# A change to a kernel

A Trainium2 kernel in Tile for eight cores. Each change is traced through the code before it is run; then its result is given, and at the end why.

## The inputs

From the reference program:

~~~python
kernel_name = 'mk_recurrent_d1_jaxref_r8_7e2ce8'
_drawn_inputs = setup_float32
def setup_float32(seed: int=0):
    np.random.seed(seed)
    _w = jnp.asarray
    def _L0_attn_setup():
        import jax, jax.numpy as jnp
        import numpy as np
        B, S, HID = (2, 256, 512)
        H, P, N, G, K = (128, 64, 128, 8, 4)
        INTER = H * P
        CONV_DIM = INTER + 2 * G * N
        CHUNK = 128
        EPS = 1e-05
        DT_MIN, DT_MAX = (0.0, 100.0)
        def _segsum(a):
            c = a.shape[-1]
            s = jnp.cumsum(a, axis=-1)
            diff = s[..., :, None] - s[..., None, :]
            mask = jnp.tril(jnp.ones((c, c), dtype=bool))
            return jnp.where(mask, diff, -jnp.inf)
        key = jax.random.key(0)
        ks = jax.random.split(key, 4)
        proj = INTER + CONV_DIM + H
        return {'x': jax.random.normal(ks[0], (B, S, HID), jnp.float32), 'in_proj_w': jax.random.normal(ks[1], (proj, HID), jnp.float32) * 0.02, 'conv_w': jax.random.normal(ks[2], (CONV_DIM, 1, K), jnp.float32) * 0.2, 'conv_b': jnp.zeros((CONV_DIM,), jnp.float32), 'dt_bias': jnp.ones((H,), jnp.float32), 'A_log': jnp.log(jnp.arange(1, H + 1, dtype=jnp.float32)), 'D': jnp.ones((H,), jnp.float32), 'norm_w': jnp.ones((INTER,), jnp.float32), 'out_proj_w': jax.random.normal(ks[3], (HID, INTER), jnp.float32) * 0.02}
    _L0_attn_in = _L0_attn_setup()
    def _L0_ffn_setup():
        import jax, jax.numpy as jnp
        import numpy as np
        D = 512
        F = 1376
        B, S = (4, 256)
        key = jax.random.key(0)
        k_x, k_g, k_u, k_d = jax.random.split(key, 4)
        scale = 0.02
        return {'x': jax.random.normal(k_x, (B, S, D), dtype=jnp.float32), 'W_gate': jax.random.normal(k_g, (F, D), dtype=jnp.float32) * scale, 'W_up': jax.random.normal(k_u, (F, D), dtype=jnp.float32) * scale, 'W_down': jax.random.normal(k_d, (D, F), dtype=jnp.float32) * scale}
    _L0_ffn_in = _L0_ffn_setup()
    _d = {'L0_attn_x': _L0_attn_in['x'], 'L0_attn_in_proj_w': _L0_attn_in['in_proj_w'], 'L0_attn_conv_w': _L0_attn_in['conv_w'], 'L0_attn_conv_b': _L0_attn_in['conv_b'], 'L0_attn_dt_bias': _L0_attn_in['dt_bias'], 'L0_attn_A_log': _L0_attn_in['A_log'], 'L0_attn_D': _L0_attn_in['D'], 'L0_attn_norm_w': _L0_attn_in['norm_w'], 'L0_attn_out_proj_w': _L0_attn_in['out_proj_w'], 'L0_ffn_W_gate': _L0_ffn_in['W_gate'], 'L0_ffn_W_up': _L0_ffn_in['W_up'], 'L0_ffn_W_down': _L0_ffn_in['W_down']}
    _x0 = _d['L0_attn_x']
    _d['L0_attn_x'] = jax.random.normal(jax.random.fold_in(jax.random.key(0), 1), (1, 1024, 512), dtype=_x0.dtype)
    del _x0
    return _d
def setup_float32(seed=0):
    import zlib
    import numpy as np
    out = dict(_drawn_inputs(seed))
    spreads = {'L0_attn_conv_b': (0.0, 0.1),
     'L0_attn_dt_bias': (1.0, 0.6),
     'L0_attn_D': (1.0, 0.6),
     'L0_attn_norm_w': (1.0, 0.6)}
    factors = {'L0_attn_A_log': 8.0}
    for name, (base, spread) in spreads.items():
        noise = np.random.default_rng([zlib.crc32(name.encode()), seed]).standard_normal(out[name].shape)
        drawn = base * np.exp(spread * noise) if base else spread * noise
        out[name] = jnp.asarray(drawn.astype(out[name].dtype))
    for name, factor in factors.items():
        out[name] = (out[name] * factor).astype(out[name].dtype)
    return out
def setup_inputs():
    return {k: jnp.asarray(v).astype(jnp.bfloat16) for k, v in setup_float32(0).items()}
~~~

## The kernel

This version passes the check below.

~~~python
import numpy as np
import ml_dtypes
from concourse import mybir
import concourse.bass as bass
from concourse.kernels.custom_comms.mesh import tile_mesh_allgather_device, tile_mesh_alltoall_device
F = mybir.dt.float32
B = mybir.dt.bfloat16
AF = mybir.ActivationFunctionType
OP = mybir.AluOpType
ET = mybir.EngineType
AX = mybir.AxisListType
ALL8 = ("core_a", "core_b", "hbm")
GROUP = [list(range(8))]
def input_shard_spec():
    return {
        "L0_attn_dt_bias": (ALL8,),
        "L0_attn_A_log": (ALL8,),
        "L0_attn_D": (ALL8,),
        "L0_attn_norm_w": (ALL8,),
        "L0_attn_out_proj_w": (None, ALL8),
        "L0_ffn_W_gate": (ALL8, None),
        "L0_ffn_W_up": (ALL8, None),
        "L0_ffn_W_down": (None, ALL8),
    }
def kernel(tc, ins, outs):
    nc = tc.nc
    v, s, q, pe, sp = nc.vector, nc.scalar, nc.gpsimd, nc.tensor, nc.sync
    x, w = ins["L0_attn_x"], ins["L0_attn_in_proj_w"]
    convw, convb = ins["L0_attn_conv_w"], ins["L0_attn_conv_b"]
    out = outs[0]
    def bcast(ap1d, n, parts):
        a = ap1d[:]
        return bass.AP(a.tensor, a.offset, [[0, parts], [1, n]])
    oh = np.zeros((128, 2048), np.float32)
    for b in (0, 64):
        for i in range(3):
            for h in range(16):
                oh[b + i * 16 + h, h * 128:(h + 1) * 128] = 1.0
    ident_d = nc.inline_tensor(np.eye(128, dtype=ml_dtypes.bfloat16), name="ident_c")
    tri_d = nc.inline_tensor(np.triu(np.ones((128, 128), np.float32)), name="tri_c")
    oh_d = nc.inline_tensor(oh.astype(ml_dtypes.bfloat16), name="onehot_c")
    with tc.sbuf_pool(name="const", bufs=1) as cp, tc.sbuf_pool(name="work", bufs=2) as wp, \
            tc.psum_pool(name="ps", bufs=1) as pp, \
            tc.manual_schedule(engines={ET.PE, ET.Activation, ET.DVE, ET.Pool, ET.SP}):
        def ipt():
            return pp.tile([128, 512], F, name="ip", tag="ip", bufs=2)
        def tpb():
            return pp.tile([128, 1024], B, name="tpb", tag="tp", bufs=2)
        def tpf():
            return pp.tile([128, 512], F, name="tpf", tag="tp", bufs=2)
        def big():
            return pp.tile([128, 1024], F, name="big", tag="big", bufs=2)
        s.preload_act_table_set("natural_log_exp_and_others")
        pid = sp.partition_id()
        xs = cp.tile([128, 8, 512], B, name="xs", tag="t8a")
        for i in range(4):
            sp.dma_start(out=xs[:, 2 * i:2 * i + 2, :],
                         in_=x[0, 256 * i:256 * i + 256, :].rearrange("(c p) d -> p c d", p=128))
        ident = cp.tile([128, 128], B, name="ident")
        sp.dma_start(out=ident[:], in_=ident_d[:, :])
        wfg = cp.tile([86, 2, 512], B, name="wfg")
        wfu = cp.tile([86, 2, 512], B, name="wfu")
        wfd = cp.tile([128, 4, 172], B, name="wfd")
        sp.dma_start(out=wfg[:], in_=ins["L0_ffn_W_gate"][:, :].rearrange("(i p) d -> p i d", p=86))
        wBT = cp.tile([128, 4, 128], B, name="wBT")
        wCT = cp.tile([128, 4, 128], B, name="wCT")
        wdtT = cp.tile([128, 4, 16], B, name="wdtT")
        whT = cp.tile([128, 4, 1024], B, name="whT", tag="t8b")
        wgT = cp.tile([128, 4, 1024], B, name="wgT")
        wo = cp.tile([128, 8, 512], B, name="wo")
        sp.dma_start_transpose(out=wBT[:], in_=w[bass.ds(pid * 128 + 16384, 128), :])
        sp.dma_start_transpose(out=wCT[:], in_=w[bass.ds(pid * 128 + 17408, 128), :])
        sp.dma_start_transpose(out=wdtT[:], in_=w[bass.ds(pid * 16 + 18432, 16), :])
        dtb = cp.tile([128, 16], B, name="dtb")
        al = cp.tile([128, 16], B, name="al")
        sp.dma_start(out=dtb[:], in_=bcast(ins["L0_attn_dt_bias"], 16, 128))
        sp.dma_start(out=al[:], in_=bcast(ins["L0_attn_A_log"], 16, 128))
        sp.dma_start_transpose(out=whT[:], in_=w[bass.ds(pid * 1024 + 8192, 1024), :])
        tri = cp.tile([128, 128], F, name="tri")
        sp.dma_start(out=tri[:], in_=tri_d[:, :])
        cwb = cp.tile([128, 10, 4], B, name="cwb")
        cbb = cp.tile([128, 10], B, name="cbb")
        for (t0, nt, mul, off) in ((0, 1, 128, 8192), (1, 1, 128, 9216), (2, 8, 1024, 0)):
            n = nt * 128
            sp.dma_start(out=cwb[:, t0:t0 + nt, :],
                         in_=convw[bass.ds(pid * mul + off, n), 0, :].rearrange("(t p) k -> p t k", p=128))
            sp.dma_start(out=cbb[:, t0:t0 + nt],
                         in_=convb[bass.ds(pid * mul + off, n)].rearrange("(t p) -> p t", p=128))
        sp.dma_start_transpose(out=wgT[:], in_=w[bass.ds(pid * 1024, 1024), :])
        R = cp.tile([128, 4, 2048], B, name="R", tag="t16")
        sp.dma_start(out=R[:, 0, :], in_=oh_d[:, :])
        sp.dma_start(out=wfu[:], in_=ins["L0_ffn_W_up"][:, :].rearrange("(i p) d -> p i d", p=86))
        sp.dma_start(out=wfd[:], in_=ins["L0_ffn_W_down"][:, :].rearrange("(r p) f -> p r f", p=128))
        Db = cp.tile([128, 8], B, name="Db")
        Da = ins["L0_attn_D"][:]
        for two in range(2):
            sp.dma_start(out=Db[64 * two:64 * two + 64, :],
                         in_=bass.AP(Da.tensor, Da.offset + two, [[0, 64], [2, 8]]))
        nwb = cp.tile([128, 8], B, name="nwb")
        sp.dma_start(out=nwb[:], in_=ins["L0_attn_norm_w"][:].rearrange("(t p) -> p t", p=128))
        sp.dma_start_transpose(out=wo[:], in_=ins["L0_attn_out_proj_w"][:, :])
        xcol = cp.tile([128, 8, 64], B, name="xcol")
        sp.dma_start(out=xcol[:], in_=x[0, :, bass.ds(pid * 64, 64)].rearrange("(c p) f -> p c f", p=128))
        eps = cp.tile([128, 1], F, name="eps")
        q.memset(eps[:], 1e-5)
        mhalf = cp.tile([128, 1], F, name="mhalf")
        q.memset(mhalf[:], -0.5)
        onesf = cp.tile([128, 128], F, name="onesf")
        q.memset(onesf[:], 1.0)
        ones1 = cp.tile([128, 1], B, name="ones1")
        q.memset(ones1[:], 1.0)
        L = cp.tile([128, 4, 128], B, name="L")
        sp3 = cp.tile([128, 4, 2, 64], B, name="sp3")
        q.memset(sp3[:], -1.0)
        raw = cp.tile([128, 10, 516], B, name="raw")
        q.memset(raw[:, :, 0:4], 0.0)
        st = cp.tile([128, 8, 6], F, name="st")
        mv = cp.tile([128, 8, 2], F, name="mv")
        lnv = cp.tile([128, 8], F, name="lnv")
        rstd = cp.tile([128, 8], F, name="rstd")
        xnT = cp.tile([128, 4, 1024], B, name="xnT")
        wgfT = cp.tile([128, 4, 172], B, name="wgfT")
        wufT = cp.tile([128, 4, 172], B, name="wufT")
        wdfT = cp.tile([86, 2, 512], B, name="wdfT")
        def stats(c):
            v.bn_stats(out=st[:, c, :], in_=xs[:, c, :])
        def aggr(hf):
            for c in range(4 * hf, 4 * hf + 4):
                v.bn_aggr(out=mv[:, c, :], in_=st[:, c, :])
            sl = slice(4 * hf, 4 * hf + 4)
            s.activation(lnv[:, sl], mv[:, sl, 1], AF.Ln, bias=eps[:, 0:1])
            s.activation(rstd[:, sl], lnv[:, sl], AF.Exp, scale=-0.5)
        def norm(c):
            v.tensor_scalar(xs[:, c, :], xs[:, c, :], mv[:, c, 0:1], rstd[:, c:c + 1], OP.subtract, OP.mult)
        def xpose(c):
            pt = tpb()
            for k in range(4):
                pe.transpose(pt[:, k * 128:(k + 1) * 128], xs[:, c, k * 128:(k + 1) * 128], ident[:])
            s.copy(xnT[:, :, c * 128:(c + 1) * 128], pt[:, 0:512].rearrange("p (k t) -> p k t", k=4))
        def ffn_wT(src, dst, cpy):
            p = tpb()
            for k in range(4):
                for i in range(2):
                    pe.transpose(p[:, k * 172 + i * 86:k * 172 + i * 86 + 86], src[:, i, k * 128:(k + 1) * 128],
                                 ident[0:86, 0:86])
            cpy(dst[:], p[:, 0:688].rearrange("p (k f) -> p k f", k=4))
        for c in range(4):
            stats(c)
        aggr(0)
        stats(4)
        stats(5)
        ffn_wT(wfg, wgfT, s.copy)
        for c in range(4):
            norm(c)
            xpose(c)
        stats(6)
        stats(7)
        aggr(1)
        cw = cp.tile([128, 10, 4], F, name="cw")
        cb = cp.tile([128, 10], F, name="cb")
        hsT = cp.tile([128, 8, 1024], B, name="hsT")
        BT = cp.tile([128, 1024], B, name="BT")
        CT = cp.tile([128, 1024], B, name="CT")
        sg = cp.tile([128, 8, 1024], B, name="sg")
        def inproj(lw, m, hf):
            p = ipt()
            for k in range(4):
                pe.matmul(p[:], lw[:, k, m * 128:(m + 1) * 128], xnT[:, k, hf * 512:(hf + 1) * 512],
                          start=(k == 0), stop=(k == 3))
            return p
        def ip_raw(t, hf):
            lw, m = ((wBT, 0), (wCT, 0))[t] if t < 2 else (whT, t - 2)
            p = inproj(lw, m, hf)
            s.copy(raw[:, t, 4:516], p[:])
        def dst(t, hf):
            sl = slice(hf * 512, (hf + 1) * 512)
            return (BT[:, sl], CT[:, sl])[t] if t < 2 else hsT[:, t - 2, sl]
        def conv(t, hf):
            pr = []
            for k in range(4):
                a = wp.tile([128, 512], B, name=f"pr{k}", tag=f"pr{k}", bufs=2)
                v.tensor_scalar(a[:], raw[:, t, 1 + k:513 + k], cw[:, t, k:k + 1], None, OP.mult)
                pr.append(a)
            v.tensor_tensor(pr[1][:], pr[0][:], pr[1][:], OP.add)
            v.tensor_tensor(pr[2][:], pr[2][:], pr[3][:], OP.add)
            v.tensor_tensor(dst(t, hf), pr[1][:], pr[2][:], OP.add)
            if hf == 0:
                q.tensor_copy(raw[:, t, 0:4], raw[:, t, 512:516])
        def silu(t, hf):
            s.activation(dst(t, hf), dst(t, hf), AF.Silu, bias=cb[:, t:t + 1])
        def gate(m, hf):
            p = inproj(wgT, m, hf)
            s.activation(sg[:, m, hf * 512:(hf + 1) * 512], p[:], AF.Silu)
        ip_raw(0, 0)
        ip_raw(1, 0)
        for c in range(4, 8):
            norm(c)
            xpose(c)
        nA = cp.tile([128, 16], F, name="nA")
        s.activation(nA[:], al[:], AF.Exp)
        pd = tpf()
        for c in range(8):
            for k in range(4):
                pe.matmul(pd[:, c * 16:(c + 1) * 16], xnT[:, k, c * 128:(c + 1) * 128], wdtT[:, k, :],
                          start=(k == 0), stop=(k == 3))
        def bh(t):
            return t[:].unsqueeze(1).to_broadcast([128, 8, 16])
        def small(nm):
            return cp.tile([128, 8, 16], F, name=nm)
        z, za, e1, l1, dt, adt = (small(n) for n in ("z", "za", "e1", "l1", "dt", "adt"))
        v.tensor_tensor(z[:], pd[:, 0:128].rearrange("p (c h) -> p c h", h=16), bh(dtb), OP.add)
        v.scalar_tensor_tensor(za[:], z[:], -1.0, z[:], OP.mult, OP.min)
        ip_raw(2, 0)
        s.activation(e1[:], za[:], AF.Exp)
        s.activation(l1[:], e1[:], AF.Ln, bias=1.0)
        v.tensor_copy(cw[:], cwb[:])
        v.tensor_copy(cb[:], cbb[:])
        conv(0, 0)
        v.scalar_tensor_tensor(dt[:], z[:], 0.0, l1[:], OP.max, OP.add)
        v.tensor_scalar(dt[:], dt[:], 0.0, 100.0, OP.max, OP.min)
        v.tensor_tensor(adt[:], dt[:], bh(nA), OP.mult)
        ip_raw(3, 0)
        pa = tpf()
        adt2 = adt[:].rearrange("p c h -> p (c h)")
        pe.matmul(pa[:, 0:128], tri[:], adt2, start=True, stop=True)
        pe.matmul(pa[:, 128:256], onesf[:], adt2, start=True, stop=True)
        ac = cp.tile([128, 2, 8, 16], F, name="ac")
        v.tensor_copy(ac[:], pa[:, 0:256].rearrange("p (a c h) -> p a c h", a=2, c=8))
        A0, A1 = ac[:, 0, :, :], ac[:, 1, :, :]
        eA, cdec, dd, dcy = (small(n) for n in ("eA", "cdec", "dd", "dcy"))
        v.tensor_tensor(dd[:], A0, A1, OP.subtract)
        v.tensor_scalar(dd[:], dd[:], 0.0, None, OP.min)
        ip_raw(4, 0)
        s.activation(eA[:], A0, AF.Exp, scale=-1.0)
        s.activation(cdec[:], A1, AF.Exp, scale=-1.0)
        s.activation(dcy[:], dd[:], AF.Exp)
        r1, r2 = small("r1"), small("r2")
        def part(i):
            return sp3[:, :, :, i * 16:(i + 1) * 16]
        def cb4(a):
            return a.rearrange("p (c b) h -> p c b h", b=2)
        v.tensor_copy(part(0), cb4(A0))
        v.tensor_tensor(cb4(r1[:]), cb4(A0), part(0), OP.subtract)
        v.tensor_copy(part(1), cb4(r1[:]))
        v.tensor_tensor(cb4(r2[:]), cb4(r1[:]), part(1), OP.subtract)
        v.tensor_copy(part(2), cb4(r2[:]))
        ip_raw(5, 0)
        conv(1, 0)
        pl = tpb()
        for j in range(4):
            pe.transpose(pl[:, j * 128:(j + 1) * 128], sp3[:, j, :, :].rearrange("p b r -> p (b r)"), ident[:])
        v.tensor_copy(L[:], pl[:, 0:512].rearrange("p (j l) -> p j l", j=4))
        for j in range(1, 4):
            q.tensor_copy(R[:, j, :], R[:, 0, :])
        for j in range(4):
            for b in range(2):
                sp.dma_start(out=R[64 * b + 48:64 * b + 51, j, :].rearrange("i (h l) -> i h l", h=16),
                             in_=L[64 * b:64 * b + 48, j, :])
        ip_raw(6, 0)
        conv(2, 0)
        silu(0, 0)
        ip_raw(7, 0)
        silu(1, 0)
        conv(3, 0)
        ip_raw(8, 0)
        silu(2, 0)
        conv(4, 0)
        ip_raw(9, 0)
        silu(3, 0)
        conv(5, 0)
        gate(0, 0)
        gate(1, 0)
        silu(4, 0)
        conv(6, 0)
        gate(2, 0)
        gate(3, 0)
        silu(5, 0)
        conv(7, 0)
        gate(4, 0)
        silu(6, 0)
        gate(5, 0)
        conv(8, 0)
        gate(6, 0)
        silu(7, 0)
        gate(7, 0)
        conv(9, 0)
        hT = cp.tile([86, 2, 1024], B, name="hT")
        ffn_wT(wfu, wufT, v.tensor_copy)
        p = tpb()
        for r in range(4):
            for i in range(2):
                pe.transpose(p[0:86, i * 512 + r * 128:i * 512 + r * 128 + 128], wfd[:, r, i * 86:(i + 1) * 86], ident[:])
        v.tensor_copy(wdfT[:], p[0:86, :].rearrange("p (i d) -> p i d", i=2))
        first = True
        for hf in range(2):
            for i in range(2):
                pgate = ipt()
                for k in range(4):
                    pe.matmul(pgate[0:86, :], wgfT[:, k, i * 86:(i + 1) * 86], xnT[:, k, hf * 512:(hf + 1) * 512],
                              start=(k == 0), stop=(k == 3))
                fg = wp.tile([86, 512], B, name="fg", tag="fg", bufs=1)
                s.activation(fg[:], pgate[0:86, :], AF.Silu)
                pup = ipt()
                for k in range(4):
                    pe.matmul(pup[0:86, :], wufT[:, k, i * 86:(i + 1) * 86], xnT[:, k, hf * 512:(hf + 1) * 512],
                              start=(k == 0), stop=(k == 3))
                v.tensor_tensor(hT[:, i, hf * 512:(hf + 1) * 512], fg[:], pup[0:86, :], OP.mult)
                if first:
                    silu(8, 0)
                    first = False
        silu(9, 0)
        sendF = cp.tile([128, 8, 8, 64], B, name="sendF", tag="t8a")
        def ffn_down(c):
            pf = ipt()
            for i in range(2):
                pe.matmul(pf[:], hT[:, i, c * 128:(c + 1) * 128], wdfT[:, i, :], start=(i == 0), stop=(i == 1))
            s.copy(sendF[:, :, c, :], pf[:].rearrange("p (j f) -> p j f", j=8))
        E = {}
        def decay(j, u):
            ps = []
            for b in range(2):
                c = 2 * j + b
                if u == 0:
                    E[c] = wp.tile([128, 2048], B, name="E", tag="E", bufs=6)
                pb = ipt()
                pe.matmul(pb[:], L[64 * b:64 * b + 51, j, :], R[64 * b:64 * b + 51, j, u * 512:(u + 1) * 512],
                          start=True, stop=True)
                ps.append(pb)
            for b in range(2):
                s.activation(ps[b][:], ps[b][:], AF.Relu, scale=-1.0)
                s.activation(E[2 * j + b][:, u * 512:(u + 1) * 512], ps[b][:], AF.Exp, scale=-1.0)
        groups = [[0, 1, 2, 3], [4, 5, 6], [7]]
        where = {c: (gi, ci) for gi, g in enumerate(groups) for ci, c in enumerate(g)}
        sendS = [cp.tile([128, 8, len(g), 64], B, name=f"sendS{gi}") for gi, g in enumerate(groups)]
        dg = cp.tile([128, 8, 128], B, name="dg")
        T = {}
        def stA(c):
            sl = slice(c * 128, (c + 1) * 128)
            pt = tpb()
            for t in range(8):
                pe.transpose(pt[:, t * 128:(t + 1) * 128], hsT[:, t, sl], ident[:])
            xch = wp.tile([128, 16, 64], B, name="xch")
            T["xch", c] = xch
            v.tensor_tensor(xch[:], pt[:].rearrange("p (h e) -> p h e", h=16),
                            dt[:, c, :].unsqueeze(2).to_broadcast([128, 16, 64]), OP.mult)
            pg = tpf()
            pe.matmul(pg[:, 0:128], BT[:, sl], CT[:, sl], start=True, stop=True)
            G = wp.tile([128, 128], B, name="G")
            v.tensor_tensor(G[:], pg[:, 0:128], tri[:], OP.mult)
            if c < 7:
                xcd = wp.tile([128, 16, 64], B, name="xcd")
                T["xcd", c] = xcd
                q.tensor_tensor(xcd[:], xch[:], dcy[:, c, :].unsqueeze(2).to_broadcast([128, 16, 64]), OP.mult)
                pb = tpb()
                pe.transpose(pb[:, 0:128], BT[:, sl], ident[:])
                bt = wp.tile([128, 128], B, name="bt")
                T["bt", c] = bt
                s.copy(bt[:], pb[:, 0:128])
            M = E[c][:].rearrange("p (h l) -> p h l", h=16)
            v.tensor_tensor(M, M, G[:].unsqueeze(1).to_broadcast([128, 16, 128]), OP.mult)
        def stYo(c):
            sl = slice(c * 128, (c + 1) * 128)
            po = big()
            S = T.pop(("S", c))
            for j in range(2):
                pe.matmul(po[:, j * 512:(j + 1) * 512], CT[:, sl], S[:, j * 512:(j + 1) * 512], start=True, stop=True)
            yo = wp.tile([128, 1024], B, name="yo", bufs=1)
            T["yo", c] = yo
            v.tensor_tensor(yo[:].rearrange("p (h e) -> p h e", h=16), po[:].rearrange("p (h e) -> p h e", h=16),
                            eA[:, c, :].unsqueeze(2).to_broadcast([128, 16, 64]), OP.mult)
        def stS(c):
            pst = big()
            xf = T.pop(("xcd", c))[:].rearrange("p h e -> p (h e)")
            bt = T.pop(("bt", c))
            Sd = T.pop(("Sd", c), None)
            for j in range(2):
                o = slice(j * 512, (j + 1) * 512)
                pe.matmul(pst[:, o], bt[:], xf[:, o], start=True, stop=(Sd is None))
                if Sd is not None:
                    pe.matmul(pst[:, o], ident[:], Sd[:, o], start=False, stop=True)
            S = wp.tile([128, 1024], B, name="S")
            s.copy(S[:], pst[:])
            T["S", c + 1] = S
            if c < 6:
                Sd = wp.tile([128, 1024], B, name="Sd", bufs=1)
                q.tensor_tensor(Sd[:].rearrange("p (h e) -> p h e", h=16), S[:].rearrange("p (h e) -> p h e", h=16),
                                cdec[:, c + 1, :].unsqueeze(2).to_broadcast([128, 16, 64]), OP.mult)
                T["Sd", c + 1] = Sd
        def stY(c):
            sl = slice(c * 128, (c + 1) * 128)
            py = big()
            xch, Mt, yo = T.pop(("xch", c)), E.pop(c), T.pop(("yo", c), None)
            for t in range(8):
                o = slice(t * 128, (t + 1) * 128)
                for two in range(2):
                    h = 2 * t + two
                    pe.matmul(py[64 * two:64 * two + 64, o], xch[:, h, :], Mt[:, h * 128:(h + 1) * 128],
                              start=True, stop=False, skip_group_check=True)
                pe.matmul(py[:, o], dg[:, t, :], hsT[:, t, sl], start=False, stop=(yo is None), skip_group_check=True)
                if yo is not None:
                    pe.matmul(py[:, o], yo[:, o], ident[:], start=False, stop=True, skip_group_check=True)
            g = wp.tile([128, 8, 128], B, name="g")
            T["g", c] = g
            v.tensor_tensor(g[:], py[:].rearrange("p (t l) -> p t l", t=8), sg[:, :, sl], OP.mult)
            g2 = wp.tile([128, 8, 128], B, name="g2", bufs=1)
            T["g2", c] = g2
            if c < 7:
                q.tensor_tensor(g2[:], g[:], g[:], OP.mult)
            else:
                s.activation(g2[:], g[:], AF.Square)
        def stO(c):
            g, g2 = T.pop(("g", c)), T.pop(("g2", c))
            pq = tpf()
            for t in range(8):
                pe.matmul(pq[:, 0:1], g2[:, t, :], ones1[:], start=(t == 0), stop=(t == 7))
            vv = wp.tile([128, 1], F, name="vv")
            v.tensor_scalar(vv[:], pq[:, 0:1], 1.0 / 1024.0, 1e-5, OP.mult, OP.add)
            rr = wp.tile([128, 1], F, name="rr")
            q.tensor_tensor(rr[:], vv[:], mhalf[:, 0:1], OP.pow)
            pr = ipt()
            for t in range(8):
                pe.matmul(pr[:], g[:, t, :], wo[:, t, :], start=(t == 0), stop=(t == 7))
            gi, ci = where[c]
            s.activation(sendS[gi][:, :, ci, :], pr[:].rearrange("p (j f) -> p j f", j=8), AF.Copy, scale=rr[:, 0:1])
        def prep():
            nw = cp.tile([128, 8], F, name="nw")
            v.tensor_copy(nw[:], nwb[:])
            for t in range(8):
                v.tensor_scalar(wo[:, t, :], wo[:, t, :], nw[:, t:t + 1], None, OP.mult)
            Dc = cp.tile([128, 8], F, name="Dc")
            v.tensor_copy(Dc[:], Db[:])
            for t in range(8):
                v.tensor_scalar(dg[:, t, :], ident[:], Dc[:, t:t + 1], None, OP.mult)
        def exchange(gi):
            n = 64 * len(groups[gi])
            if "late" not in state:
                state["late"] = cp.tile([128, 8192], B, name="late", tag="t16")
            o = 512 * groups[gi][0]
            recv = state["late"][:, o:o + 8 * n].rearrange("p (r f) -> p r f", r=8)
            tile_mesh_alltoall_device(tc, recv, sendS[gi][:].rearrange("p j c f -> p j (c f)"),
                                      replica_groups=GROUP)
            return recv
        def finish(gi, recv):
            g = groups[gi]
            n = 64 * len(g)
            ss = cp.tile([128, n], F, name=f"ss{gi}")
            v.tensor_reduce(ss[:], recv.rearrange("p r f -> p f r"), AX.X, OP.add)
            v.tensor_tensor(ss[:], ss[:], sf[:, g[0] * 64:g[0] * 64 + n], OP.mult)
            fin = cp.tile([128, n], B, name=f"fin{gi}")
            v.tensor_tensor(fin[:], ss[:], xcol[:, g[0]:g[0] + len(g), :].rearrange("p c f -> p (c f)"), OP.add)
            o = 4096 + 512 * g[0]
            gath = state["late"][:, o:o + 8 * n].rearrange("p (r f) -> p r f", r=8)
            tile_mesh_allgather_device(tc, gath, fin[:], "R P F -> S P R F", replica_groups=GROUP)
            for ci, c in enumerate(g):
                sp.dma_start(out=out[0, c * 128:(c + 1) * 128, :].rearrange("p (r f) -> p r f", r=8),
                             in_=gath[:, :, ci * 64:(ci + 1) * 64])
        prep()
        for t in range(10):
            ip_raw(t, 1)
            if t % 2 == 1 and t < 8:
                decay(0, t // 2)
        for u in range(2):
            decay(1, u)
        conv(0, 1)
        stA(0)
        conv(1, 1)
        def slot(c, fill):
            if c + 1 < 8:
                stA(c + 1)
            fill(0)
            if c > 0:
                stYo(c)
            if c < 7:
                stS(c)
            fill(1)
            if c > 0:
                stO(c - 1)
            stY(c)
            fill(2)
        def fill0(k):
            if k == 0:
                decay(1, 2)
                decay(1, 3)
                conv(2, 1)
            elif k == 1:
                ffn_down(0)
                ffn_down(1)
                decay(2, 0)
            else:
                decay(2, 1)
                conv(3, 1)
        def fill1(k):
            if k == 0:
                decay(2, 2)
                conv(4, 1)
            elif k == 1:
                ffn_down(2)
                ffn_down(3)
                decay(2, 3)
            else:
                conv(5, 1)
        def fill2(k):
            if k == 0:
                decay(3, 0)
                conv(6, 1)
            elif k == 1:
                ffn_down(4)
                ffn_down(5)
                decay(3, 1)
            else:
                conv(7, 1)
        def fill_none(k):
            pass
        state = {}
        slot(0, fill0)
        slot(1, fill1)
        slot(2, fill2)
        decay(3, 2)
        decay(3, 3)
        ffn_down(6)
        ffn_down(7)
        conv(8, 1)
        conv(9, 1)
        for t in range(10):
            silu(t, 1)
            if t < 8:
                gate(t, 1)
        recvF = cp.tile([128, 8, 512], B, name="recvF", tag="t8b")
        tile_mesh_alltoall_device(tc, recvF[:], sendF[:].rearrange("p j c f -> p j (c f)"), replica_groups=GROUP)
        fsum = cp.tile([128, 512], F, name="fsum")
        sf = cp.tile([128, 512], F, name="sf")
        def fill3(k):
            if k == 2:
                v.tensor_reduce(fsum[:], recvF[:].rearrange("p r f -> p f r"), AX.X, OP.add)
                s.activation(sf[:], fsum[:], AF.Silu)
        slot(3, fill3)
        slot(4, fill_none)
        rv0 = exchange(0)
        slot(5, fill_none)
        finish(0, rv0)
        slot(6, fill_none)
        slot(7, fill_none)
        rv1 = exchange(1)
        stO(7)
        rv2 = exchange(2)
        finish(1, rv1)
        finish(2, rv2)
~~~

## The check

Each version is built for the chip and then run in the instruction-level simulator with its race detector on. The run must end, and the outputs must be finite and agree with the reference within bounds. A version can fail by a data race, a semaphore race, a deadlock, NaN or inf, wrong values, a read of memory that it has not written, or a refusal by the build. The simulator fills memory that was never written with NaN and refuses most reads of bytes that still belong to an earlier tile. Tile gives a tile its slot at its first write; tiles of one tag take their slots in the order in which the code first writes them, while other ready work may be reordered; a deadlock over slots is found when the kernel is built.

## Change 1, to the kernel above

~~~diff
--- before.py
+++ after.py
@@ -62,6 +62,7 @@
         wfu = cp.tile([86, 2, 512], B, name="wfu")
         wfd = cp.tile([128, 4, 172], B, name="wfd")
         sp.dma_start(out=wfg[:], in_=ins["L0_ffn_W_gate"][:, :].rearrange("(i p) d -> p i d", p=86))
+        sp.dma_start(out=wfu[:], in_=ins["L0_ffn_W_up"][:, :].rearrange("(i p) d -> p i d", p=86))
         wBT = cp.tile([128, 4, 128], B, name="wBT")
         wCT = cp.tile([128, 4, 128], B, name="wCT")
         wdtT = cp.tile([128, 4, 16], B, name="wdtT")
@@ -76,6 +77,8 @@
         sp.dma_start(out=dtb[:], in_=bcast(ins["L0_attn_dt_bias"], 16, 128))
         sp.dma_start(out=al[:], in_=bcast(ins["L0_attn_A_log"], 16, 128))
         sp.dma_start_transpose(out=whT[:], in_=w[bass.ds(pid * 1024 + 8192, 1024), :])
+        R = cp.tile([128, 4, 2048], B, name="R", tag="t16")
+        sp.dma_start(out=R[:, 0, :], in_=oh_d[:, :])
         tri = cp.tile([128, 128], F, name="tri")
         sp.dma_start(out=tri[:], in_=tri_d[:, :])
         cwb = cp.tile([128, 10, 4], B, name="cwb")
@@ -86,11 +89,8 @@
                          in_=convw[bass.ds(pid * mul + off, n), 0, :].rearrange("(t p) k -> p t k", p=128))
             sp.dma_start(out=cbb[:, t0:t0 + nt],
                          in_=convb[bass.ds(pid * mul + off, n)].rearrange("(t p) -> p t", p=128))
+        sp.dma_start(out=wfd[:], in_=ins["L0_ffn_W_down"][:, :].rearrange("(r p) f -> p r f", p=128))
         sp.dma_start_transpose(out=wgT[:], in_=w[bass.ds(pid * 1024, 1024), :])
-        R = cp.tile([128, 4, 2048], B, name="R", tag="t16")
-        sp.dma_start(out=R[:, 0, :], in_=oh_d[:, :])
-        sp.dma_start(out=wfu[:], in_=ins["L0_ffn_W_up"][:, :].rearrange("(i p) d -> p i d", p=86))
-        sp.dma_start(out=wfd[:], in_=ins["L0_ffn_W_down"][:, :].rearrange("(r p) f -> p r f", p=128))
         Db = cp.tile([128, 8], B, name="Db")
         Da = ins["L0_attn_D"][:]
         for two in range(2):
@@ -103,8 +103,6 @@
         sp.dma_start(out=xcol[:], in_=x[0, :, bass.ds(pid * 64, 64)].rearrange("(c p) f -> p c f", p=128))
         eps = cp.tile([128, 1], F, name="eps")
         q.memset(eps[:], 1e-5)
-        mhalf = cp.tile([128, 1], F, name="mhalf")
-        q.memset(mhalf[:], -0.5)
         onesf = cp.tile([128, 128], F, name="onesf")
         q.memset(onesf[:], 1.0)
         ones1 = cp.tile([128, 1], B, name="ones1")
@@ -112,8 +110,8 @@
         L = cp.tile([128, 4, 128], B, name="L")
         sp3 = cp.tile([128, 4, 2, 64], B, name="sp3")
         q.memset(sp3[:], -1.0)
-        raw = cp.tile([128, 10, 516], B, name="raw")
-        q.memset(raw[:, :, 0:4], 0.0)
+        zero = cp.tile([128, 1], F, name="zero")
+        q.memset(zero[:], 0.0)
         st = cp.tile([128, 8, 6], F, name="st")
         mv = cp.tile([128, 8, 2], F, name="mv")
         lnv = cp.tile([128, 8], F, name="lnv")
@@ -150,6 +148,7 @@
         stats(4)
         stats(5)
         ffn_wT(wfg, wgfT, s.copy)
+        ffn_wT(wfu, wufT, s.copy)
         for c in range(4):
             norm(c)
             xpose(c)
@@ -162,35 +161,38 @@
         BT = cp.tile([128, 1024], B, name="BT")
         CT = cp.tile([128, 1024], B, name="CT")
         sg = cp.tile([128, 8, 1024], B, name="sg")
-        def inproj(lw, m, hf):
-            p = ipt()
-            for k in range(4):
-                pe.matmul(p[:], lw[:, k, m * 128:(m + 1) * 128], xnT[:, k, hf * 512:(hf + 1) * 512],
+        raws = {}
+        def inproj(p, lw, m, hf):
+            for k in range(4):
+                pe.matmul(p, lw[:, k, m * 128:(m + 1) * 128], xnT[:, k, hf * 512:(hf + 1) * 512],
                           start=(k == 0), stop=(k == 3))
-            return p
         def ip_raw(t, hf):
             lw, m = ((wBT, 0), (wCT, 0))[t] if t < 2 else (whT, t - 2)
-            p = inproj(lw, m, hf)
-            s.copy(raw[:, t, 4:516], p[:])
-        def dst(t, hf):
-            sl = slice(hf * 512, (hf + 1) * 512)
-            return (BT[:, sl], CT[:, sl])[t] if t < 2 else hsT[:, t - 2, sl]
-        def conv(t, hf):
+            if hf == 0:
+                raws[t] = wp.tile([128, 1028], B, name="raw", bufs=4)
+                q.memset(raws[t][:, 0:4], 0.0)
+            p = ipt()
+            inproj(p[:], lw, m, hf)
+            s.copy(raws[t][:, 4 + hf * 512:516 + hf * 512], p[:])
+        def dst(t):
+            return (BT[:], CT[:])[t] if t < 2 else hsT[:, t - 2, :]
+        def conv(t):
+            raw = raws.pop(t)
             pr = []
             for k in range(4):
-                a = wp.tile([128, 512], B, name=f"pr{k}", tag=f"pr{k}", bufs=2)
-                v.tensor_scalar(a[:], raw[:, t, 1 + k:513 + k], cw[:, t, k:k + 1], None, OP.mult)
+                a = wp.tile([128, 1024], B, name=f"pr{k}", tag=f"pr{k}", bufs=1)
+                v.tensor_scalar(a[:], raw[:, 1 + k:1025 + k], cw[:, t, k:k + 1], None, OP.mult)
                 pr.append(a)
             v.tensor_tensor(pr[1][:], pr[0][:], pr[1][:], OP.add)
             v.tensor_tensor(pr[2][:], pr[2][:], pr[3][:], OP.add)
-            v.tensor_tensor(dst(t, hf), pr[1][:], pr[2][:], OP.add)
-            if hf == 0:
-                q.tensor_copy(raw[:, t, 0:4], raw[:, t, 512:516])
-        def silu(t, hf):
-            s.activation(dst(t, hf), dst(t, hf), AF.Silu, bias=cb[:, t:t + 1])
-        def gate(m, hf):
-            p = inproj(wgT, m, hf)
-            s.activation(sg[:, m, hf * 512:(hf + 1) * 512], p[:], AF.Silu)
+            v.tensor_tensor(dst(t), pr[1][:], pr[2][:], OP.add)
+        def silu(t):
+            s.activation(dst(t), dst(t), AF.Silu, bias=cb[:, t:t + 1])
+        def gate(m):
+            p = big()
+            for hf in range(2):
+                inproj(p[:, hf * 512:(hf + 1) * 512], wgT, m, hf)
+            s.activation(sg[:, m, :], p[:], AF.Silu)
         ip_raw(0, 0)
         ip_raw(1, 0)
         for c in range(4, 8):
@@ -210,16 +212,15 @@
         z, za, e1, l1, dt, adt = (small(n) for n in ("z", "za", "e1", "l1", "dt", "adt"))
         v.tensor_tensor(z[:], pd[:, 0:128].rearrange("p (c h) -> p c h", h=16), bh(dtb), OP.add)
         v.scalar_tensor_tensor(za[:], z[:], -1.0, z[:], OP.mult, OP.min)
-        ip_raw(2, 0)
+        ip_raw(0, 1)
         s.activation(e1[:], za[:], AF.Exp)
         s.activation(l1[:], e1[:], AF.Ln, bias=1.0)
         v.tensor_copy(cw[:], cwb[:])
         v.tensor_copy(cb[:], cbb[:])
-        conv(0, 0)
         v.scalar_tensor_tensor(dt[:], z[:], 0.0, l1[:], OP.max, OP.add)
         v.tensor_scalar(dt[:], dt[:], 0.0, 100.0, OP.max, OP.min)
         v.tensor_tensor(adt[:], dt[:], bh(nA), OP.mult)
-        ip_raw(3, 0)
+        ip_raw(1, 1)
         pa = tpf()
         adt2 = adt[:].rearrange("p c h -> p (c h)")
         pe.matmul(pa[:, 0:128], tri[:], adt2, start=True, stop=True)
@@ -230,7 +231,7 @@
         eA, cdec, dd, dcy = (small(n) for n in ("eA", "cdec", "dd", "dcy"))
         v.tensor_tensor(dd[:], A0, A1, OP.subtract)
         v.tensor_scalar(dd[:], dd[:], 0.0, None, OP.min)
-        ip_raw(4, 0)
+        ip_raw(2, 0)
         s.activation(eA[:], A0, AF.Exp, scale=-1.0)
         s.activation(cdec[:], A1, AF.Exp, scale=-1.0)
         s.activation(dcy[:], dd[:], AF.Exp)
@@ -244,96 +245,106 @@
         v.tensor_copy(part(1), cb4(r1[:]))
         v.tensor_tensor(cb4(r2[:]), cb4(r1[:]), part(1), OP.subtract)
         v.tensor_copy(part(2), cb4(r2[:]))
-        ip_raw(5, 0)
-        conv(1, 0)
+        ip_raw(2, 1)
         pl = tpb()
         for j in range(4):
             pe.transpose(pl[:, j * 128:(j + 1) * 128], sp3[:, j, :, :].rearrange("p b r -> p (b r)"), ident[:])
         v.tensor_copy(L[:], pl[:, 0:512].rearrange("p (j l) -> p j l", j=4))
-        for j in range(1, 4):
-            q.tensor_copy(R[:, j, :], R[:, 0, :])
         for j in range(4):
+            if j > 0:
+                q.tensor_copy(R[:, j, :], R[:, 0, :])
             for b in range(2):
                 sp.dma_start(out=R[64 * b + 48:64 * b + 51, j, :].rearrange("i (h l) -> i h l", h=16),
                              in_=L[64 * b:64 * b + 48, j, :])
-        ip_raw(6, 0)
-        conv(2, 0)
-        silu(0, 0)
-        ip_raw(7, 0)
-        silu(1, 0)
-        conv(3, 0)
-        ip_raw(8, 0)
-        silu(2, 0)
-        conv(4, 0)
-        ip_raw(9, 0)
-        silu(3, 0)
-        conv(5, 0)
-        gate(0, 0)
-        gate(1, 0)
-        silu(4, 0)
-        conv(6, 0)
-        gate(2, 0)
-        gate(3, 0)
-        silu(5, 0)
-        conv(7, 0)
-        gate(4, 0)
-        silu(6, 0)
-        gate(5, 0)
-        conv(8, 0)
-        gate(6, 0)
-        silu(7, 0)
-        gate(7, 0)
-        conv(9, 0)
+        E = {}
+        def dmm(out_, j, b, u):
+            pe.matmul(out_, L[64 * b:64 * b + 51, j, :], R[64 * b:64 * b + 51, j, u * 512:(u + 1) * 512],
+                      start=True, stop=True)
+        def decay2(j, u, pool):
+            if u == 0:
+                E[j] = wp.tile([128, 2, 2048], B, name="E", tag="E", bufs=3)
+            p = big()
+            for b in range(2):
+                dmm(p[:, b * 512:(b + 1) * 512], j, b, u)
+            clamp_exp(p, E[j][:, :, u * 512:(u + 1) * 512], p[:].rearrange("p (b f) -> p b f", b=2), pool)
+        def clamp_exp(p, dst_, src, pool):
+            if pool:
+                {"P": q, "D": v}[pool].tensor_scalar(p[:], p[:], 0.0, None, OP.min)
+                s.activation(dst_, src, AF.Exp)
+            else:
+                s.activation(p[:], p[:], AF.Relu, scale=-1.0)
+                s.activation(dst_, src, AF.Exp, scale=-1.0)
+        def decay1(c, u, pool):
+            j, b = c // 2, c % 2
+            if j not in E:
+                E[j] = wp.tile([128, 2, 2048], B, name="E", tag="E", bufs=3)
+            p = ipt()
+            dmm(p[:], j, b, u)
+            clamp_exp(p, E[j][:, b, u * 512:(u + 1) * 512], p[:], pool)
         hT = cp.tile([86, 2, 1024], B, name="hT")
-        ffn_wT(wfu, wufT, v.tensor_copy)
-        p = tpb()
-        for r in range(4):
-            for i in range(2):
-                pe.transpose(p[0:86, i * 512 + r * 128:i * 512 + r * 128 + 128], wfd[:, r, i * 86:(i + 1) * 86], ident[:])
-        v.tensor_copy(wdfT[:], p[0:86, :].rearrange("p (i d) -> p i d", i=2))
-        first = True
-        for hf in range(2):
-            for i in range(2):
-                pgate = ipt()
-                for k in range(4):
-                    pe.matmul(pgate[0:86, :], wgfT[:, k, i * 86:(i + 1) * 86], xnT[:, k, hf * 512:(hf + 1) * 512],
-                              start=(k == 0), stop=(k == 3))
-                fg = wp.tile([86, 512], B, name="fg", tag="fg", bufs=1)
-                s.activation(fg[:], pgate[0:86, :], AF.Silu)
-                pup = ipt()
-                for k in range(4):
-                    pe.matmul(pup[0:86, :], wufT[:, k, i * 86:(i + 1) * 86], xnT[:, k, hf * 512:(hf + 1) * 512],
-                              start=(k == 0), stop=(k == 3))
-                v.tensor_tensor(hT[:, i, hf * 512:(hf + 1) * 512], fg[:], pup[0:86, :], OP.mult)
-                if first:
-                    silu(8, 0)
-                    first = False
-        silu(9, 0)
         sendF = cp.tile([128, 8, 8, 64], B, name="sendF", tag="t8a")
+        def wd_T():
+            p = tpb()
+            for r in range(4):
+                for i in range(2):
+                    pe.transpose(p[0:86, i * 512 + r * 128:i * 512 + r * 128 + 128],
+                                 wfd[:, r, i * 86:(i + 1) * 86], ident[:])
+            s.copy(wdfT[:], p[0:86, :].rearrange("p (i d) -> p i d", i=2))
+        def ffn_up(hf, i):
+            sl = slice(hf * 512, (hf + 1) * 512)
+            pgate = ipt()
+            for k in range(4):
+                pe.matmul(pgate[0:86, :], wgfT[:, k, i * 86:(i + 1) * 86], xnT[:, k, sl],
+                          start=(k == 0), stop=(k == 3))
+            fg = wp.tile([86, 512], B, name="fg", tag="fg", bufs=2)
+            s.activation(fg[:], pgate[0:86, :], AF.Silu)
+            pup = ipt()
+            for k in range(4):
+                pe.matmul(pup[0:86, :], wufT[:, k, i * 86:(i + 1) * 86], xnT[:, k, sl],
+                          start=(k == 0), stop=(k == 3))
+            v.tensor_tensor(hT[:, i, sl], fg[:], pup[0:86, :], OP.mult)
         def ffn_down(c):
             pf = ipt()
             for i in range(2):
                 pe.matmul(pf[:], hT[:, i, c * 128:(c + 1) * 128], wdfT[:, i, :], start=(i == 0), stop=(i == 1))
             s.copy(sendF[:, :, c, :], pf[:].rearrange("p (j f) -> p j f", j=8))
-        E = {}
-        def decay(j, u):
-            ps = []
-            for b in range(2):
-                c = 2 * j + b
-                if u == 0:
-                    E[c] = wp.tile([128, 2048], B, name="E", tag="E", bufs=6)
-                pb = ipt()
-                pe.matmul(pb[:], L[64 * b:64 * b + 51, j, :], R[64 * b:64 * b + 51, j, u * 512:(u + 1) * 512],
-                          start=True, stop=True)
-                ps.append(pb)
-            for b in range(2):
-                s.activation(ps[b][:], ps[b][:], AF.Relu, scale=-1.0)
-                s.activation(E[2 * j + b][:, u * 512:(u + 1) * 512], ps[b][:], AF.Exp, scale=-1.0)
+        conv(0)
+        ip_raw(3, 0)
+        conv(1)
+        ip_raw(3, 1)
+        conv(2)
+        k = 0
+        for t in range(4, 10):
+            ip_raw(t, 0)
+            decay2(k // 4, k % 4, None)
+            k += 1
+            ip_raw(t, 1)
+            conv(t - 1)
+            if t >= 8:
+                decay2(k // 4, k % 4, None)
+                k += 1
         groups = [[0, 1, 2, 3], [4, 5, 6], [7]]
         where = {c: (gi, ci) for gi, g in enumerate(groups) for ci, c in enumerate(g)}
         sendS = [cp.tile([128, 8, len(g), 64], B, name=f"sendS{gi}") for gi, g in enumerate(groups)]
         dg = cp.tile([128, 8, 128], B, name="dg")
         T = {}
+        Gall = cp.tile([128, 8, 128], B, name="Gall")
+        btall = cp.tile([128, 8, 128], B, name="btall")
+        def bc_all():
+            pb = tpb()
+            for c in range(8):
+                pe.transpose(pb[:, c * 128:(c + 1) * 128], BT[:, c * 128:(c + 1) * 128], ident[:])
+            s.copy(btall[:], pb[:].rearrange("p (c n) -> p c n", c=8))
+            for hf in range(2):
+                pg = ipt()
+                for c in range(4):
+                    sl = slice((4 * hf + c) * 128, (4 * hf + c + 1) * 128)
+                    pe.matmul(pg[:, c * 128:(c + 1) * 128], BT[:, sl], CT[:, sl], start=True, stop=True)
+                v.tensor_tensor(Gall[:, 4 * hf:4 * hf + 4, :], pg[:].rearrange("p (c l) -> p c l", c=4),
+                                tri[:].unsqueeze(1).to_broadcast([128, 4, 128]), OP.mult)
+        def stM(c):
+            M = E[c // 2][:, c % 2, :].rearrange("p (h l) -> p h l", h=16)
+            v.tensor_tensor(M, M, Gall[:, c, :].unsqueeze(1).to_broadcast([128, 16, 128]), OP.mult)
         def stA(c):
             sl = slice(c * 128, (c + 1) * 128)
             pt = tpb()
@@ -343,21 +354,10 @@
             T["xch", c] = xch
             v.tensor_tensor(xch[:], pt[:].rearrange("p (h e) -> p h e", h=16),
                             dt[:, c, :].unsqueeze(2).to_broadcast([128, 16, 64]), OP.mult)
-            pg = tpf()
-            pe.matmul(pg[:, 0:128], BT[:, sl], CT[:, sl], start=True, stop=True)
-            G = wp.tile([128, 128], B, name="G")
-            v.tensor_tensor(G[:], pg[:, 0:128], tri[:], OP.mult)
             if c < 7:
                 xcd = wp.tile([128, 16, 64], B, name="xcd")
                 T["xcd", c] = xcd
                 q.tensor_tensor(xcd[:], xch[:], dcy[:, c, :].unsqueeze(2).to_broadcast([128, 16, 64]), OP.mult)
-                pb = tpb()
-                pe.transpose(pb[:, 0:128], BT[:, sl], ident[:])
-                bt = wp.tile([128, 128], B, name="bt")
-                T["bt", c] = bt
-                s.copy(bt[:], pb[:, 0:128])
-            M = E[c][:].rearrange("p (h l) -> p h l", h=16)
-            v.tensor_tensor(M, M, G[:].unsqueeze(1).to_broadcast([128, 16, 128]), OP.mult)
         def stYo(c):
             sl = slice(c * 128, (c + 1) * 128)
             po = big()
@@ -371,11 +371,11 @@
         def stS(c):
             pst = big()
             xf = T.pop(("xcd", c))[:].rearrange("p h e -> p (h e)")
-            bt = T.pop(("bt", c))
+            bt = btall[:, c, :]
             Sd = T.pop(("Sd", c), None)
             for j in range(2):
                 o = slice(j * 512, (j + 1) * 512)
-                pe.matmul(pst[:, o], bt[:], xf[:, o], start=True, stop=(Sd is None))
+                pe.matmul(pst[:, o], bt, xf[:, o], start=True, stop=(Sd is None))
                 if Sd is not None:
                     pe.matmul(pst[:, o], ident[:], Sd[:, o], start=False, stop=True)
             S = wp.tile([128, 1024], B, name="S")
@@ -389,7 +389,8 @@
         def stY(c):
             sl = slice(c * 128, (c + 1) * 128)
             py = big()
-            xch, Mt, yo = T.pop(("xch", c)), E.pop(c), T.pop(("yo", c), None)
+            xch, yo = T.pop(("xch", c)), T.pop(("yo", c), None)
+            Mt = E[c // 2][:, c % 2, :]
             for t in range(8):
                 o = slice(t * 128, (t + 1) * 128)
                 for two in range(2):
@@ -404,19 +405,15 @@
             v.tensor_tensor(g[:], py[:].rearrange("p (t l) -> p t l", t=8), sg[:, :, sl], OP.mult)
             g2 = wp.tile([128, 8, 128], B, name="g2", bufs=1)
             T["g2", c] = g2
-            if c < 7:
-                q.tensor_tensor(g2[:], g[:], g[:], OP.mult)
-            else:
-                s.activation(g2[:], g[:], AF.Square)
+            s.activation(g2[:], g[:], AF.Square)
         def stO(c):
             g, g2 = T.pop(("g", c)), T.pop(("g2", c))
             pq = tpf()
             for t in range(8):
                 pe.matmul(pq[:, 0:1], g2[:, t, :], ones1[:], start=(t == 0), stop=(t == 7))
-            vv = wp.tile([128, 1], F, name="vv")
-            v.tensor_scalar(vv[:], pq[:, 0:1], 1.0 / 1024.0, 1e-5, OP.mult, OP.add)
             rr = wp.tile([128, 1], F, name="rr")
-            q.tensor_tensor(rr[:], vv[:], mhalf[:, 0:1], OP.pow)
+            s.activation(rr[:], pq[:, 0:1], AF.Ln, bias=eps[:, 0:1], scale=1.0 / 1024.0)
+            s.activation(rr[:], rr[:], AF.Exp, scale=-0.5)
             pr = ipt()
             for t in range(8):
                 pe.matmul(pr[:], g[:, t, :], wo[:, t, :], start=(t == 0), stop=(t == 7))
@@ -454,92 +451,68 @@
             for ci, c in enumerate(g):
                 sp.dma_start(out=out[0, c * 128:(c + 1) * 128, :].rearrange("p (r f) -> p r f", r=8),
                              in_=gath[:, :, ci * 64:(ci + 1) * 64])
+        state = {}
+        conv(9)
         prep()
-        for t in range(10):
-            ip_raw(t, 1)
-            if t % 2 == 1 and t < 8:
-                decay(0, t // 2)
-        for u in range(2):
-            decay(1, u)
-        conv(0, 1)
+        wd_T()
+        ffn_up(0, 0)
+        ffn_up(0, 1)
+        silu(0)
+        silu(1)
+        ffn_up(1, 0)
+        ffn_up(1, 1)
+        bc_all()
+        for c in range(8):
+            ffn_down(c)
+        recvF = cp.tile([128, 8, 512], B, name="recvF", tag="t8b")
+        tile_mesh_alltoall_device(tc, recvF[:], sendF[:].rearrange("p j c f -> p j (c f)"), replica_groups=GROUP)
+        fsum = cp.tile([128, 512], F, name="fsum")
+        sf = cp.tile([128, 512], F, name="sf")
+        q.tensor_tensor(fsum[:], recvF[:, 0, :], recvF[:, 1, :], OP.add)
+        for rr_ in range(2, 8):
+            q.tensor_tensor(fsum[:], fsum[:], recvF[:, rr_, :], OP.add)
+        stM(0)
+        stM(1)
+        for t in range(8):
+            gate(t)
+            silu(t + 2)
         stA(0)
-        conv(1, 1)
-        def slot(c, fill):
+        s.activation(sf[:], fsum[:], AF.Silu)
+        s.preload_act_table_set("natural_log_exp_and_others")
+        def slot(c, units):
+            n = 0
+            def fill(k):
+                nonlocal n
+                for _ in range(k):
+                    if n < len(units):
+                        decay1(*units[n], "D" if n % 2 else None)
+                        n += 1
+            if c > 0:
+                stYo(c)
             if c + 1 < 8:
                 stA(c + 1)
-            fill(0)
-            if c > 0:
-                stYo(c)
+                if c > 0:
+                    stM(c + 1)
+            fill(1)
             if c < 7:
                 stS(c)
             fill(1)
             if c > 0:
                 stO(c - 1)
+            fill(1)
             stY(c)
-            fill(2)
-        def fill0(k):
-            if k == 0:
-                decay(1, 2)
-                decay(1, 3)
-                conv(2, 1)
-            elif k == 1:
-                ffn_down(0)
-                ffn_down(1)
-                decay(2, 0)
-            else:
-                decay(2, 1)
-                conv(3, 1)
-        def fill1(k):
-            if k == 0:
-                decay(2, 2)
-                conv(4, 1)
-            elif k == 1:
-                ffn_down(2)
-                ffn_down(3)
-                decay(2, 3)
-            else:
-                conv(5, 1)
-        def fill2(k):
-            if k == 0:
-                decay(3, 0)
-                conv(6, 1)
-            elif k == 1:
-                ffn_down(4)
-                ffn_down(5)
-                decay(3, 1)
-            else:
-                conv(7, 1)
-        def fill_none(k):
-            pass
-        state = {}
-        slot(0, fill0)
-        slot(1, fill1)
-        slot(2, fill2)
-        decay(3, 2)
-        decay(3, 3)
-        ffn_down(6)
-        ffn_down(7)
-        conv(8, 1)
-        conv(9, 1)
-        for t in range(10):
-            silu(t, 1)
-            if t < 8:
-                gate(t, 1)
-        recvF = cp.tile([128, 8, 512], B, name="recvF", tag="t8b")
-        tile_mesh_alltoall_device(tc, recvF[:], sendF[:].rearrange("p j c f -> p j (c f)"), replica_groups=GROUP)
-        fsum = cp.tile([128, 512], F, name="fsum")
-        sf = cp.tile([128, 512], F, name="sf")
-        def fill3(k):
-            if k == 2:
-                v.tensor_reduce(fsum[:], recvF[:].rearrange("p r f -> p f r"), AX.X, OP.add)
-                s.activation(sf[:], fsum[:], AF.Silu)
-        slot(3, fill3)
-        slot(4, fill_none)
+            fill(len(units))
+        un = {c: [(c, u) for u in range(4)] for c in range(4, 8)}
+        slot(0, un[4])
+        slot(1, un[5])
+        slot(2, un[6])
+        slot(3, un[7])
+        slot(4, [])
         rv0 = exchange(0)
-        slot(5, fill_none)
+        slot(5, [])
         finish(0, rv0)
-        slot(6, fill_none)
-        slot(7, fill_none)
+        slot(6, [])
+        slot(7, [])
         rv1 = exchange(1)
         stO(7)
         rv2 = exchange(2)
~~~

### Trace

**Step 1. The diff, hunk by hunk.**
- DMA loads of `wfu`, `R[:, 0, :]` and `wfd` move earlier on SP.
- `mhalf` and the constant `raw` go; an unread `zero` arrives.
- `ffn_wT(wfu, wufT, s.copy)` moves before `norm(0)`.
- `raws[t]` is [128,1028], 4 buffers. `conv`, `silu` and `gate` cover 1024 tokens; `pr0..3` are [128,1024] with one buffer; `gate` uses tag `big`.
- The `R` copies interleave with the row DMAs.
- `E` becomes three [128,2,2048] buffers, written by `decay2` (`big`) or `decay1` (`ip`), with an optional DVE clamp.
- `Gall`, `btall`, `bc_all` and `stM` replace the per-chunk `G` and `bt`.
- `stO` uses Ln and Exp; the `g2` square goes to ACT.
- The FFN exchange moves before the slots, its sum goes to Pool, and a second table preload appears.

**Step 2. `raws` and `conv`.** Does `conv` read anything unwritten? Columns 0:4 come from `q.memset(raws[t][:, 0:4], 0.0)`, 4:516 from half 0 and 516:1028 from half 1. Tap k reads `1 + k:1025 + k`, so 1:1025 at k=0 and 4:1028 at k=3. All are written, and k=3 is the current token, as before. `conv(0)` follows `ip_raw(0, 1)`; in the loop, t=4 runs `conv(3)` after `ip_raw(3, 1)`, and t=9 runs `conv(8)`; `conv(9)` follows the loop. The old carry copy is therefore unnecessary.

**Step 3. Slots of `raw`.** Tiles 0 to 3 take four slots. Tile 4's memset on Pool needs `conv(0)`, which stands before the loop; tile 9 needs `conv(5)`, issued at t=6. Each `pr` buffer is reused after earlier adds in program order. No wait points forward.

**Step 4. The `R` rows.** The copy `R[:, j, :]` from `R[:, 0, :]` for j=1 now comes after the DMAs into rows 48:51 and 112:115 of j=0. Does block 1 keep block 0's rows? It receives them, but the very next DMAs write `R[64 * b + 48:64 * b + 51, j, :]` for b=0 and 1. Those are exactly the polluted rows, and the other rows still hold the one-hot values. Tile orders Pool against the DMA by overlap. The values agree with the old kernel.

**Step 5. Filling `E`.** The loop makes one `decay2` at t=4..7 and two at t=8 and 9, eight in all: k=0..3 fill `E[0]`, k=4..7 fill `E[1]`. Each fills both b halves, one bank each of a `big` tile. `slot(0)` and `slot(1)` fill the two halves of `E[2]`; `slot(2)` and `slot(3)` those of `E[3]`. In each slot three `fill(1)` plus `fill(len(units))` run all four units.

**Step 6. Is `E[3]` stuck on three slots?** Its first write is `decay1(6, 0, ...)` in `slot(2)`. It reuses the slot of `E[0]`, last read by `stY(1)` in `slot(1)`, an earlier instruction. `stM(0)` and `stM(1)` run before the slots; slot c≥1 runs `stM(c + 1)`, so chunk 4 is multiplied in slot 3 (filled in slot 0), chunk 5 in slot 4 and chunk 7 in slot 6 (filled in slot 3). Each precedes its `stY`.

**Step 7. Clamp operands.** The dictionary names Pool on PSUM, which the Trainium skill's PSUM page forbids. The only calls pass `None` or `"D"`, so the engine is always DVE or ACT. `min(x,0)` then Exp equals `exp(-relu(-x))`, and the fp32 write to PSUM is legal.

**Step 8. `bc_all`.** `silu(0)` and `silu(1)` precede it. Eight bf16 transposes fill 2048 bytes, one bank. Four single matmuls per `pg` use disjoint 128-column ranges; a later start clears bits, not data, and no group accumulates there, so earlier columns survive. `tri` is broadcast over four chunks of 128.

**Step 9. Other rotating tiles.** In slot c, `stYo(c)` reads `S` written by `stS(c-1)`. `xch(c+1)` needs `stY(c-1)` finished, `xcd(c+1)` needs `stS(c-1)`, `g(c)` needs `stO(c-2)`, and `g2(c)` needs `stO(c-1)` from the same slot, before `stY(c)`. All lie behind. PSUM stays at 2 + 2 + 4 banks.

**Step 10. FFN and exchange.** `wd_T` precedes `ffn_down`; `ffn_up` covers both halves. `recvF` reuses `whT`'s tag after `ip_raw(9, 1)`; `sendF` reuses `xs` after `xpose(7)`. The Pool sum adds ranks 0 and 1, then 2 to 7, in fp32. `sf` is written before `finish(0, rv0)`. `late` takes `R`'s slot after slot 3, in `exchange(0)`. Internals of the exchange are not printed.

**Step 11. `stO` and tables.** `exp(-0.5*ln(pq/1024 + eps))` is the old power; `eps` was set to 1e-5. All eight `gate` calls and `silu(2..9)` precede `stA(0)`, and `dg` and `wo` are prepared by `prep`. The second preload follows the last Silu; Relu, Copy, Square, Ln and Exp remain.

**Step 12. SBUF total.** Constant pool: about 144,650 bytes. The work pool is 8192 (`pr`) + 8224 (`raw`) + 2048 (`fg`) + 24576 (`E`) + 8192 (`xch`, `xcd`) + 2048 (`yo`) + 6144 (`S`, `Sd`) + 6144 (`g`, `g2`) + 64 = 65,632. Sum: about 210,280, plus roughly 300 of padding to 32 bytes. The Trainium skill's SBUF page gives about 208 KiB usable, 212,992 bytes. About 2.4 KB remains; the passing version sits about 2 KB lower. It fits, barring unseen scratch.

**Step 13. Weighing.** No fault is found. The riskiest new access is the three-slot `E` reuse by `decay1(6, 0)`, closed by `stY(1)` in `slot(1)`; the tight space is the remaining doubt. The forecast is a pass.

Verdict before the run: it passes the check (chance of passing: 84 in 100).

### Result

The version passed the check.

## Why change 1 passed

A near version was refused by the build:

~~~text
AssertionError: tensor_tensor on nc.gpsimd: min with in0 dt.float32, in1 dt.float32 and out dt.float32 has no Pool-engine datapath: with a floating-point out the Pool engine runs only pow, or add, subtract and mult on floating-point inputs (neuron-cc: NCC_IBIR766 "the Pool engine only supports pow/add/subtract/mult for float TensorTensor", or NCC_IXCG966 / NCC_IXCG083 when in0 is a 32- or 64-bit integer); use nc.vector.tensor_tensor
~~~

From that version to this one:

~~~diff
--- before.py
+++ after.py
@@ -270,5 +270,5 @@
         def clamp_exp(p, dst_, src, pool):
             if pool:
-                q.tensor_tensor(p[:], p[:], zero[:, 0:1].to_broadcast(list(p.shape)), OP.min)
+                {"P": q, "D": v}[pool].tensor_scalar(p[:], p[:], 0.0, None, OP.min)
                 s.activation(dst_, src, AF.Exp)
             else:
@@ -317,10 +317,10 @@
         for t in range(4, 10):
             ip_raw(t, 0)
-            decay2(k // 4, k % 4, k % 2 == 1)
+            decay2(k // 4, k % 4, None)
             k += 1
             ip_raw(t, 1)
             conv(t - 1)
             if t >= 8:
-                decay2(k // 4, k % 4, k % 2 == 1)
+                decay2(k // 4, k % 4, None)
                 k += 1
         groups = [[0, 1, 2, 3], [4, 5, 6], [7]]
@@ -486,5 +486,5 @@
                 for _ in range(k):
                     if n < len(units):
-                        decay1(*units[n], n % 2 == 0)
+                        decay1(*units[n], "D" if n % 2 else None)
                         n += 1
             if c > 0:
~~~

The place where this rewrite could most easily have broken is the clamp of the decay exponents. In `clamp_exp`, `p` comes from `big()` or `ipt()`, so it is fp32 in PSUM. The near version clamped it with `q.tensor_tensor(..., OP.min)`, and the message refuses exactly that: with a floating-point output, a Pool `tensor_tensor` runs only pow, or add, subtract and mult on floating-point inputs. The message decides that case. The Trainium skill's PSUM page gives a second bar, which the message does not name: Pool cannot touch PSUM at all.

Here the line is `{"P": q, "D": v}[pool].tensor_scalar(p[:], p[:], 0.0, None, OP.min)`. `decay2` always gets `None`, and `decay1` gets `"D" if n % 2 else None`, so after the matmul only DVE or ACT reads and writes `p`, in 4-byte elements, and the `"P"` entry is never chosen. The Pool work left on floats in the printed code is add and mult on SBUF tiles, such as the `fsum` sum, plus copies and memsets.

The other tight place is `E` with `bufs=3`: `decay1(6, 0, ...)` in `slot(2)` takes the slot of `E[0]`, whose last reader, `stY(1)`, is issued in `slot(1)`.

On a chip. No chip run of this version is shown, and a pass in the simulator leaves that open.

The trace in hindsight. The forecast was right. Step 7 decided it: it saw `q` offered for a PSUM operand and closed the risk with the actual arguments. It did not raise the Pool `min` rule, which the near version's message shows. Step 6 closed the `E` reuse. Recounting step 12 gives 144,630 + 65,632 = 210,262 bytes before padding (only `rr` is already counted at its padded 64), against its about 210,280. The result settles that the space suffices for the build and that the slot order has no deadlock. Step 10 left the exchange internals open; they are not printed, and the pass shows only that the simulator accepted them.

To carry over. When elementwise work may be sent to Pool, check at each call which engine the arguments really select, then check both its operation (float `tensor_tensor` `min` is refused) and whether an operand lies in PSUM.
